# A change to a kernel

A Trainium2 kernel in raw Bass. Each change is traced through the code before it is run; then its result is given, and at the end why.

## The inputs

From the reference program:

~~~python
kernel_name = 'mk_gnn_ffn_d1_gnn_r8_6e35b1'
_drawn_inputs = setup_inputs
def setup_inputs(seed: int=0):
    np.random.seed(seed)
    _w = jnp.asarray
    def _rec_inputs():
        import jax
        import jax.numpy as jnp
        _gk = jax.random.key(seed)
        x = -0.0003019 + 1 * jax.random.normal(jax.random.fold_in(_gk, 1), (1250, 1024), jnp.float32)
        src = jax.random.randint(jax.random.fold_in(_gk, 2), (20000,), 0, 1250, jnp.int32)
        dst = jnp.minimum((1250 * jax.random.uniform(jax.random.fold_in(_gk, 3), (20000,)) ** 2.0).astype(jnp.int32), 9999)
        _o = jnp.argsort(dst, stable=True)
        src = src[_o]
        dst = dst[_o]
        return (x, src, dst)
    x, src, dst = _rec_inputs()
    def _L0_gnn_setup():
        import jax, jax.numpy as jnp
        import numpy as np
        N = 2500
        E = 40000
        D_IN = 1024
        D_OUT = 1024
        key = jax.random.key(seed)
        k1, k2, k3, k4 = jax.random.split(key, 4)
        x = jax.random.normal(k1, (N, D_IN), dtype=jnp.float32)
        edge_index = jax.random.randint(k2, (2, E), 0, N, dtype=jnp.int64)
        W = jax.random.normal(k3, (D_OUT, D_IN), dtype=jnp.float32) * (1.0 / np.sqrt(D_IN))
        b = jax.random.normal(k4, (D_OUT,), dtype=jnp.float32) * 0.01
        return {'x': x, 'edge_index': edge_index, 'W': W, 'b': b}
    _L0_gnn_all = _L0_gnn_setup()
    _L0_gnn_in = {k: v for k, v in _L0_gnn_all.items() if k in ('W', 'b')}
    del _L0_gnn_all
    def _L0_ffn_setup():
        import jax, jax.numpy as jnp
        import numpy as np
        EPS = 1e-05
        def _quantize(W):
            gamma = jnp.mean(jnp.abs(W))
            return jnp.clip(jnp.round(W / (gamma + EPS)), -1.0, 1.0)
        key = jax.random.key(seed)
        k_x, k_w1, k_b1, k_w2, k_b2 = jax.random.split(key, 5)
        n_embd = 1024
        d_ff = 4 * n_embd
        B, S = (4, 512)
        bound1 = 1.0 / np.sqrt(n_embd)
        bound2 = 1.0 / np.sqrt(d_ff)
        x = jax.random.normal(k_x, (B, S, n_embd), dtype=jnp.float32)
        W1 = jax.random.uniform(k_w1, (d_ff, n_embd), jnp.float32, -bound1, bound1)
        b1 = jax.random.uniform(k_b1, (d_ff,), jnp.float32, -bound1, bound1)
        W2 = jax.random.uniform(k_w2, (n_embd, d_ff), jnp.float32, -bound2, bound2)
        b2 = jax.random.uniform(k_b2, (n_embd,), jnp.float32, -bound2, bound2)
        return {'x': x, 'W1': W1, 'b1': b1, 'W2': W2, 'b2': b2}
    _L0_ffn_all = _L0_ffn_setup()
    _L0_ffn_in = {k: v for k, v in _L0_ffn_all.items() if k in ('W1', 'b1', 'W2', 'b2')}
    del _L0_ffn_all
    return {'x': x, 'src': src, 'dst': dst, 'L0_gnn_W': _L0_gnn_in['W'], 'L0_gnn_b': _L0_gnn_in['b'], 'L0_ffn_W1': _L0_ffn_in['W1'], 'L0_ffn_b1': _L0_ffn_in['b1'], 'L0_ffn_W2': _L0_ffn_in['W2'], 'L0_ffn_b2': _L0_ffn_in['b2']}
def setup_inputs(seed=0):
    import zlib
    import numpy as np
    out = dict(_drawn_inputs(seed))
    spreads = {}
    factors = {'L0_gnn_b': 7.337, 'L0_ffn_b1': 64.0, 'L0_ffn_b2': 64.0}
    for name, (base, spread) in spreads.items():
        noise = np.random.default_rng([zlib.crc32(name.encode()), seed]).standard_normal(out[name].shape)
        drawn = base * np.exp(spread * noise) if base else spread * noise
        out[name] = jnp.asarray(drawn.astype(out[name].dtype))
    for name, factor in factors.items():
        out[name] = (out[name] * factor).astype(out[name].dtype)
    return out
~~~

## The kernel

This version passes the check below. Parts that the changes do not touch are left out, as marked.

~~~python
from contextlib import ExitStack
import concourse.bass as bass
from concourse import mybir
F32 = mybir.dt.float32
F16 = mybir.dt.float16
BF16 = mybir.dt.bfloat16
F8 = mybir.dt.float8e4
I32 = mybir.dt.int32
ALU = mybir.AluOpType
ACT = mybir.ActivationFunctionType
AX = mybir.AxisListType
P = 128
NODES = 1250
EDGES = 20000
D = 1024
F = 4096
TILE = 125
NT = NODES // TILE
ET = EDGES // TILE
GROUP = 4
EG = ET // GROUP
KD = D // P
KF = F // P
HALF = D // 2
EPS = 1e-5
LNS = float(2 ** 10)
TOP = float(2 ** 14)
EXACT16 = 2048
DIGIT = 256.0
DIGIT_MAX = 127
EXPONENT = 0x7F800000
ROUND = 12582912.0
THIRD = 417
THIRDS = 3
COLS = THIRD * THIRDS
SLOT_S, SLOT_D = THIRD + 1, TILE + 1
SLOTS = 4 * GROUP
MAX_STEPS = EG // 2
SHIFT = NT * MAX_STEPS + 2 * NT
BLOCKS = ((0, 500), (500, 500), (1000, 250))
WCH = D
NCH = D * F // (P * WCH)
WG_LOADS = 4
WG_K = KD // WG_LOADS
WG_BEFORE = 3
RAW = 3
DEG_TILES = 16
DEG_CHUNKS = ET // DEG_TILES
DEG_RING = 6
A_WG = 2 * KD * NODES
A_SIZE = A_WG + 2 * KD * D
A_SRC = 4 * KD * TILE
A_DST = A_SRC + (SLOTS + 1) * SLOT_S
A_DIGITS = A_DST + SLOTS * SLOT_D + SLOTS % 2
B_H = 0
B_C = 2 * NT * D
B_CLO = B_C + NT * COLS
B_IOTA = B_CLO + NT * COLS // 2 + 1
B_IDX = B_IOTA + THIRD + 1
B_IOTA_DST = B_IDX + 2 * 4 * (ET + NT)
B_REST = B_IOTA_DST + TILE * GROUP
B_W2 = 0
B_HID = KF * D // 2
B_SIZE = B_HID + KF * 2 * BLOCKS[0][1]
TURN_BANK, H_BANK, C_BANK, SUM_BANK = 0, 2, 4, 7
AGG_BANKS = (4, 2)
UP_BANKS = (6, 7, 2, 3)
DOWN_BANKS = (4, 0)
def gnn_ffn(nc, x, src_t, dst_t, dst_g, wg_t, bg, w1_t, b1, w2_t, b2, out):
    ctx = ExitStack()
    with ctx:
        def sb(name, shape, dt):
            return ctx.enter_context(nc.sbuf_tensor(name, shape, dt))
        def sem(name):
            return ctx.enter_context(nc.semaphore(name))
# ... lines 76 to 81 left out
        brow = sb("brow", [P, D], F32)
        ident = sb("ident", [P, P], F32)
        ones = sb("ones", [P, P], F32)
        pcol = sb("pcol", [P, 1], F32)
        b1s = sb("b1s", [P, KF], F32)
        small = sb("small", [P, 96], F32)
        small_i = sb("small_i", [P, 4 * NT + 3], I32)
        ps = ctx.enter_context(nc.psum_tensor("ps", [P, 8, 512], F32))
        x1b = nc.dram_tensor("x1b", (NODES, D), F32).ap()
        ln_t = area_a[:, 0:A_WG].rearrange("p (s k n) -> p s k n", s=2, k=KD)
        ln_r = area_a[:, 0:A_SRC].rearrange("p (u s k n) -> p u s k n", u=2, s=2, k=KD)
        wg = area_a[:, A_WG:A_SIZE].rearrange("p (s k n) -> p s k n", s=2, k=KD)
        wg_junk = area_a[:, A_WG:A_SIZE].bitcast(BF16)
# ... lines 95 to 98 left out
        ct_lo = area_b[:, B_CLO:B_CLO + NT * COLS // 2].bitcast(F8).rearrange("p (j n) -> p j n", j=NT)
# ... lines 100 to 122 left out
        run = area_b[:, b_run:b_run + 8 * (NT + 1)].bitcast(F32).rearrange("p (a s t) -> p a s t", a=2, s=2)
        tile_start = area_b[:, b_run + 8 * (NT + 1):b_run + 8 * (NT + 1) + 2 * NT].bitcast(F32)
        idx_i = ev[:, 0, 0:2 * ET].bitcast(I32)
        idx_g = ev[:, 0, 2 * ET:2 * ET + EDGES // EG].bitcast(I32)
        src_hi = ev[:, 1, 0:ET]
        src_f = ev[:, 1, ET:2 * ET + NT]
        w2q = area_b[:, B_W2:B_HID].bitcast(F8).rearrange("p (f n) -> p f n", f=KF)
        hid = area_b[:, B_HID:B_SIZE].rearrange("p (f s n) -> p f s n", f=KF, s=2)
        def col(a, n=1):
            return small[:, a:a + n]
        edge_max, edge_min = col(0), col(1)
        rel_a, rel_b = col(2, NT), col(12, NT)
        votes, voted = col(22, 2 * NT), col(42, 2 * NT)
        deg, dinv = col(62, NT), col(72, NT)
        h_scale, out_scale = rel_a, rel_b
        peak, peak_all = col(82), col(83)
        deg_max = col(1)
        sumsq, root, bound, back = col(84, 3), col(87, 3), col(90, 3), col(93, 3)
# ... lines 141 to 145 left out
        part = sb("part", [P, 4], F32)
        wg_sq = sb("wg_sq", [P, WG_LOADS], F32)
        scal = sb("scal", [P, 16], F32)
        s_w = scal[:, 0:1]
        s_hq = scal[:, 1:2]
        s_hid = scal[:, 2:3]
        i_w, i_hq, i_hid = scal[:, 3:4], scal[:, 4:5], scal[:, 5:6]
        s_psum_h = scal[:, 6:7]
        s_psum_hid = scal[:, 7:8]
# ... lines 155 to 160 left out
        consts_done, table_done = sem("consts_done"), sem("table_done")
        squares_done, squares_in, squares_sum = sem("squares_done"), sem("squares_in"), sem("squares_sum")
        sumsq_done, root_done, scales_done = sem("sumsq_done"), sem("root_done"), sem("scales_done")
# ... lines 164 to 166 left out
        deg_done, deg_root, peak_in, peak_done, degrees_done = (
            sem("deg_done"), sem("deg_root"), sem("peak_in"), sem("peak_done"), sem("degrees_done"))
# ... lines 169 to 175 left out
        h_done, h_out, h_hi, h_ready = sem("h_done"), sem("h_out"), sem("h_hi"), sem("h_ready")
        h_scaled, wg_scaled = sem("h_scaled"), sem("wg_scaled")
        agg_done, x1_done, x1b_done = sem("agg_done"), sem("x1_done"), sem("x1b_done")
# ... lines 179 to 181 left out
        up_done, hid_hi = sem("up_done"), sem("hid_hi")
        up_free, relu_free = sem("up_free"), sem("relu_free")
        down_done, res_in, out_done = (
            sem("down_done"), [sem("res_in0"), sem("res_in1")], sem("out_done"))
        stored = [sem("stored0"), sem("stored1")]
        dve_step, parted, masked, moved = sem("dve_step"), sem("parted"), sem("masked"), sem("moved")
        def load_base(eng, t, s):
            return eng.value_load(small_i[0:1, s * NT + t:s * NT + t + 1], min_val=0, max_val=EG + SHIFT)
        def load_before(eng, t, s):
            a = 2 * NT + s * (NT + 1) + t
            return eng.value_load(small_i[0:1, a:a + 1], min_val=0, max_val=NT * MAX_STEPS)
        def load_peak(eng):
            a = 4 * NT + 2
            return eng.value_load(small_i[0:1, a:a + 1], min_val=0, max_val=EDGES + 1)
        def edge_tile(base, step, half):
            return nc.s_assert_within((base + step * 2 + (half - SHIFT)) * GROUP, 0, ET - GROUP,
                                      skip_runtime_bounds_check_because="first + 2 steps <= EG by the table")
        def passes_before(before, end, r):
            return before * (THIRDS - 1 - r) + end * r
        def norm(k, s):
            if k < NT:
                return ln_r[:, k % 2, s, :, :]
            return ln_t[:, s, :, (k - NT) * TILE:(k - NT + 1) * TILE]
        def relu_tile(u, number):
            return xn[:, u // 2, (u % 2) * HALF:(u % 2) * HALF + number].unsqueeze(1)
        SUMS = [7] * 4 + [6] * 6
        QUANTS = [3] * 8 + [2, 1]
        EARLY = sum(QUANTS)
        assert sum(SUMS) == 2 * NCH
        order = [("sum", n) for n in range(2 * NCH)] + [("quant", n) for n in range(2 * NCH)]
        place = {chunk: n for n, chunk in enumerate(order)}
        stages = [raw[:, r, :] for r in range(RAW)] + [spare, ev[:, 0, :], ev[:, 1, :]]
# ... lines 214 to 221 left out
        def chunk_src(n):
            w, m = n // NCH, n % NCH
            if w:
                return w2_t[m * P:(m + 1) * P, :]
            q, k = m // KD, m % KD
            return w1_t[k * P:(k + 1) * P, q * WCH:(q + 1) * WCH]
        def wait_chunk(eng, kind, n):
            at = place[kind, n]
            eng.wait_ge(raw_in[slot_of[at]], 16 * slot_use[at])
            return stages[slot_of[at]]
        def quantised(n):
            w, m = n // NCH, n % NCH
            if w:
                return w2q[:, m, :]
            q, k = m // KD, m % KD
            return w1q[:, k, q * WCH:(q + 1) * WCH]
        def BESIDE(f):
            return min(EARLY + 1 + -(-f * (2 * NCH - EARLY) // KF), 2 * NCH)
        block = ctx.enter_context(nc.Block())
        def store_out(sp, i):
            sp.wait_ge(out_done, i + 3)
            sp.dma_start(out[i * TILE:(i + 1) * TILE, :], ev[0:TILE, i % 2, :]).then_inc(stored[i % 2], 16)
        @block.sync
        def _(sp):
            sent = [0]
            def load_chunk():
                n = sent[0]
                if slot_last[n] is not None:
                    kind, last = order[slot_last[n]]
                    sp.wait_ge(w_summed if kind == "sum" else w_quant, last + 1)
                elif slot_of[n] > RAW:
                    sp.wait_ge(x1b_stored[slot_of[n] - RAW - 1], 16 * NT // 2)
                sp.dma_start(stages[slot_of[n]], chunk_src(order[n][1])).then_inc(raw_in[slot_of[n]], 16)
                sent[0] += 1
            def load_x(k):
                t = k % NT
                if 2 <= k < NT + 2:
                    sp.wait_ge(xn_done, k - 1)
                elif k >= NT + 2:
                    sp.wait_ge(x1_done, k - NT - 1)
                sp.dma_start(xt[0:TILE, k % 2, :], x[t * TILE:(t + 1) * TILE, :]).then_inc(x_in[k % 2], 16)
            sp.dma_start(idx_i[0:TILE, 0:ET], src_t).then_inc(edges_in, 16)
            sp.dma_start(idx_i[0:TILE, ET:2 * ET], dst_t).then_inc(edges_in, 16)
            sp.dma_start(idx_g[0:EG, :], dst_g).then_inc(edges_in, 16)
            for s in range(WG_LOADS):
                if s == 2:
# ... lines 268 to 271 left out
            sp.dma_start(brow[:, :], bg.partition_broadcast(P)).then_inc(bg_in, 16)
            sp.dma_start(b1s[:, :], b1).then_inc(b1_in, 16)
            load_x(1)
            for t in range(NT):
# ... lines 276 to 279 left out
                    load_x(NT + 1)
                for _ in range(SUMS[t]):
                    load_chunk()
            sp.wait_ge(h_out, NT)
            sp.dma_start(brow[:, :], b2.partition_broadcast(P)).then_inc(b2_in, 16)
            for i in range(NT):
                for _ in range(QUANTS[i]):
                    load_chunk()
                if i + 2 < NT:
                    load_x(NT + i + 2)
            for _ in range(2 * NCH - EARLY):
                load_chunk()
            for s in range(2):
                sp.wait_ge(x1b_stored[s], 16 * NT // 2)
            for i in range(NT):
                if i < 2:
                    sp.wait_ge(x1_done, NT)
                else:
                    sp.wait_ge(out_done, i + 1)
# ... lines 299 to 306 left out
        def _(pool):
            nc.gpsimd.iota(tile_start[:, :], pattern=[[TILE, NT]], base=0, channel_multiplier=0,
                           allow_small_or_imprecise_dtypes=True).then_inc(pcol_done, 1)
            nc.gpsimd.iota(pcol[:, :], pattern=[[1, 1]], base=0, channel_multiplier=1,
                           allow_small_or_imprecise_dtypes=True).then_inc(pcol_done, 1)
            nc.gpsimd.iota(iota[:, :], pattern=[[1, THIRD]], base=0, channel_multiplier=0,
                           allow_small_or_imprecise_dtypes=True).then_inc(iota_done, 1)
            nc.gpsimd.iota(iota_dst[:, :, :], pattern=[[1, TILE], [0, GROUP]], base=0, channel_multiplier=0,
                           allow_small_or_imprecise_dtypes=True)
            nc.gpsimd.iota(iota_rep[:, :, :], pattern=[[1, TILE], [0, DEG_TILES]], base=0, channel_multiplier=0,
                           allow_small_or_imprecise_dtypes=True).then_inc(iota_done, 1)
            pool.wait_ge(votes_in, 1)
            nc.gpsimd.partition_all_reduce(voted, votes, P, bass.bass_isa.ReduceOp.max).then_inc(votes_done, 1)
            pool.wait_ge(peak_in, 1)
            nc.gpsimd.partition_all_reduce(peak_all, peak, P, bass.bass_isa.ReduceOp.max).then_inc(peak_done, 1)
            for k in range(KD):
                pool.wait_ge(wg_hi_done, k + 1)
                nc.gpsimd.tensor_tensor(wg[:, 1, k, :], wg_raw[:, k, :], wg[:, 0, k, :],
                                        ALU.subtract).then_inc(wg_done, 1)
            def ln_low(k):
                pool.wait_ge(turned_hi, k + 1)
                nc.gpsimd.tensor_tensor(
                    norm(k, 1), xn[:, k % 2, 0:KD * TILE].rearrange("p (b n) -> p b n", b=KD),
                    norm(k, 0), ALU.subtract).then_inc(ln_done, 1)
            def h_parts(t):
                pool.wait_ge(h_scaled, t + 1)
                nc.gpsimd.tensor_copy(h[0:TILE, 0, t, :], ev[0:TILE, t % 2, :]).then_inc(h_hi, 1)
                pool.wait_ge(h_hi, t + 1)
                nc.gpsimd.tensor_tensor(h[0:TILE, 1, t, :], ev[0:TILE, t % 2, :], h[0:TILE, 0, t, :],
                                        ALU.subtract).then_inc(h_ready, 1)
            ln_low(0)
            pool.wait_ge(degrees_done, 1)
            largest = load_peak(pool)
            for t in range(NT):
                if t >= 1:
                    h_parts(t - 1)
                with pool.If(largest <= DIGIT_MAX):
                    pool.wait_ge(c_split, t + 1)
                    nc.gpsimd.tensor_tensor(digits[0:TILE, t % 2, 1, :], digits[0:TILE, t % 2, 1, :],
                                            ct[0:TILE, t, THIRD:2 * THIRD], ALU.subtract).then_inc(c_low, 1)
                if t + 1 < NT:
                    ln_low(t + 1)
            h_parts(NT - 1)
            pool.wait_ge(b2_in, 16)
            for i in range(NT):
                pool.wait_ge(xn_done, NT + i + 1)
                nc.gpsimd.tensor_tensor(ev[0:TILE, i % 2, :], ev[0:TILE, i % 2, :], brow[0:TILE, :],
                                        ALU.add).then_inc(x1b_done, 1)
                pool.wait_ge(x1b_done, i + 1)
                pool.dma_start(x1b[i * TILE:(i + 1) * TILE, :], ev[0:TILE, i % 2, :]).then_inc(x1b_stored[i % 2], 16)
                if i >= 1:
                    ln_low(NT + i - 1)
            ln_low(2 * NT - 1)
        @block.scalar
        def _(act):
            def ln_std(k):
                act.wait_ge(var_done, k + 1)
                nc.scalar.activation(std[0:TILE, k % 2:k % 2 + 1], mean_var[0:TILE, k % 2, 1:2], ACT.Sqrt,
                                     scale=LNS ** -2, bias=eps[0:TILE, :]).then_inc(std_done, 1)
            def ln_hi(k):
                act.wait_ge(turned, k + 1)
                turned_ps = ps[:, TURN_BANK:TURN_BANK + 2, 0:4 * TILE]
                nc.scalar.activation(xn[:, k % 2, 0:KD * TILE].rearrange("p (a n) -> p a n", a=2), turned_ps, ACT.Copy)
                if k == NT:
                    act.wait_ge(h_done, NT)
                nc.scalar.activation(norm(k, 0).rearrange("p (a b) n -> p a b n", a=2),
                                     turned_ps.rearrange("p a (b n) -> p a b n", b=4),
                                     ACT.Copy).then_inc(turned_hi, 1)
# ... lines 375 to 382 left out
            nc.scalar.activation(wg_junk[:, KD * D:KD * D + KF], b1s[:, :], ACT.Square,
                                 accum_out=part[:, 2:3]).then_inc(squares_done, 1)
            act.wait_ge(bg_in, 16)
            nc.scalar.activation(wg_junk[:, KD * D + KF:KD * D + KF + D], brow[:, :], ACT.Square,
                                 accum_out=part[:, 3:4]).then_inc(squares_done, 1)
            act.wait_ge(sumsq_done, 1)
            nc.scalar.activation(root, sumsq, ACT.Sqrt).then_inc(root_done, 1)
            ln_std(0)
            act.wait_ge(scales_done, 1)
            for k in range(KD):
                if k == WG_BEFORE:
# ... lines 394 to 401 left out
            ln_std(1)
            def sum_chunks(first, number):
                for n in range(first, first + number):
                    chunk = wait_chunk(act, "sum", n)
                    nc.scalar.activation(chunk, chunk, ACT.Abs,
                                         accum_out=wabs[:, n // NCH, n % NCH:n % NCH + 1]).then_inc(w_summed, 1)
            def h_scale_up(t):
                act.wait_ge(h_out, t + 1)
                nc.scalar.activation(ev[0:TILE, t % 2, :], ev[0:TILE, t % 2, :], ACT.Copy,
                                     scale=h_scale[0:TILE, t:t + 1]).then_inc(h_scaled, 1)
            act.wait_ge(hot_used, DEG_CHUNKS)
            act.wait_ge(degrees_done, 1)
            largest = load_peak(act)
            n = 0
            for t in range(NT):
# ... lines 417 to 429 left out
                with act.If(largest > DIGIT_MAX):
                    act.wait_ge(c_done, t + 1)
                    for r in range(THIRDS):
                        last = nc.scalar.activation(ct[0:TILE, t, r * THIRD:(r + 1) * THIRD],
                                                    ps[0:TILE, C_BANK + r, 0:THIRD], ACT.Copy)
                    last.then_inc(c_hi, 1)
                sum_chunks(n, SUMS[t])
                n += SUMS[t]
            h_scale_up(NT - 1)
            def signs(m):
                w = m // NCH
                if m == 0:
                    act.wait_ge(thr_done, 1)
                    act.wait_ge(h_done, NT)
                if m == NCH:
                    act.wait_ge(thr_done, 2)
                    act.wait_ge(agg_done, NT)
                nc.scalar.activation(quantised(m), wait_chunk(act, "quant", m), ACT.Sign,
                                     bias=thr[:, w:w + 1], saturate=False).then_inc(w_sign, 1)
# ... lines 449 to 457 left out
            def hid_high(before, f, u, number):
                act.wait_ge(up_done, before + 1)
                act.wait_ge(relu_free, before + 1)
                r = relu_tile(u, number)
                nc.scalar.activation(r, ps[:, UP_BANKS[u], 0:number].unsqueeze(1), ACT.Relu,
                                     scale=s_psum_hid, bias=b1s[:, bass.ds(f, 1)]).then_inc(up_free, 1)
                act.wait_ge(up_free, before + 5)
                nc.scalar.activation(hid[:, bass.ds(f, 1), 0, 0:number], r, ACT.Copy).then_inc(hid_hi, 1)
# ... lines 466 to 481 left out
        def _(dve):
            steps, parts = [0], [0]
            def settle(ins):
                steps[0] += 1
                ins.then_inc(dve_step, 1)
                dve.wait_ge(dve_step, steps[0])
# ... lines 488 to 507 left out
            def split(ins):
                ins.then_inc(parted, 1)
                parts[0] += 1
                dve.wait_ge(parted, parts[0])
            def ln_stats(k):
                s = k % 2
                if k < NT:
                    dve.wait_ge(x_in[s], 16 * (k // 2 + 1))
                    rows = xt[0:TILE, s, :]
                else:
                    rows = ev[0:TILE, s, :]
                for b in range(2):
                    last = nc.vector.bn_stats(stats[0:TILE, s, 6 * b:6 * b + 6], rows[:, b * HALF:(b + 1) * HALF])
                settle(last)
                nc.vector.bn_aggr(mean_var[0:TILE, s, :], stats[0:TILE, s, :]).then_inc(var_done, 1)
            def ln_apply(k):
                s = k % 2
                dve.wait_ge(std_done, k + 1)
                settle(nc.vector.reciprocal(rstd[0:TILE, s:s + 1], std[0:TILE, s:s + 1]))
                if k >= 2:
                    dve.wait_ge(ln_done, k - 1)
                rows = xt[0:TILE, s, :] if k < NT else ev[0:TILE, s, :]
                nc.vector.tensor_scalar(xn[0:TILE, s, :], rows, mean_var[0:TILE, s, 0:1], rstd[0:TILE, s:s + 1],
                                        ALU.subtract, ALU.mult).then_inc(xn_done, 1)
# ... lines 532 to 543 left out
            def degree_chunk(c):
                if c >= DEG_RING:
                    dve.wait_ge(hot_used, c - DEG_RING + 1)
                nc.vector.tensor_tensor(
                    hot_lo[0:TILE, c % DEG_RING, :, :], iota_rep[0:TILE, :, :],
                    src_lo[0:TILE, c * DEG_TILES:(c + 1) * DEG_TILES].unsqueeze(1).broadcast_to((TILE, TILE, DEG_TILES)),
                    ALU.is_equal).then_inc(hot_done, 1)
            def square_sums():
                dve.wait_ge(squares_done, WG_LOADS + 2)
                nc.vector.tensor_copy(part[:, 1:2], part[:, 2:3])
                nc.vector.tensor_reduce(part[:, 0:1], wg_sq[:, :], AX.X, ALU.add).then_inc(squares_in, 1)
            for c in range(DEG_CHUNKS):
                degree_chunk(c)
# ... lines 557 to 572 left out
            while shift <= NT:
                nc.vector.tensor_copy(run[:, 1 - a, :, 0:shift], run[:, a, :, 0:shift])
                settle(nc.vector.tensor_tensor(run[:, 1 - a, :, shift:NT + 1], run[:, a, :, shift:NT + 1],
                                               run[:, a, :, 0:NT + 1 - shift], ALU.add))
                a, shift = 1 - a, 2 * shift
            settle(nc.vector.tensor_scalar(first_group, first_group, float(SHIFT), None, ALU.add))
            settle(nc.vector.scalar_tensor_tensor(rel_b, rel_b, 2.0, first_group, ALU.mult, ALU.add))
            for s, first in ((0, first_group), (1, rel_b)):
                nc.vector.scalar_tensor_tensor(small_i[:, s * NT:(s + 1) * NT], run[:, a, s, 0:NT], -2.0, first,
                                               ALU.mult, ALU.add)
            nc.vector.tensor_copy(small_i[:, 2 * NT:4 * NT + 2].rearrange("p (s t) -> p s t", s=2),
                                  run[:, a, :, :]).then_inc(table_done, 1)
            square_sums()
            ln_stats(0)
            dve.wait_ge(squares_sum, 1)
            nc.vector.tensor_copy(sumsq[:, 0:2], ps[:, H_BANK + 1, 0:2])
            nc.vector.tensor_copy(sumsq[:, 2:3], part[:, 3:4]).then_inc(sumsq_done, 1)
            dve.wait_ge(root_done, 1)
            settle(nc.vector.scalar_tensor_tensor(root[:, 2:3], root[:, 0:1], D ** 0.5, root[:, 2:3],
                                                  ALU.mult, ALU.add))
            nc.vector.tensor_scalar(bound[:, 0:1], root[:, 0:1], 1e-30, None, ALU.max)
            nc.vector.tensor_scalar(bound[:, 1:2], root[:, 2:3], 1e-30, None, ALU.max)
            settle(nc.vector.tensor_scalar(bound[:, 2:3], root[:, 1:2], float(D), None, ALU.add))
            settle(nc.vector.tensor_scalar(bound.bitcast(I32), bound.bitcast(I32), EXPONENT, None,
                                           ALU.bitwise_and))
            settle(nc.vector.reciprocal(back, bound))
            nc.vector.tensor_scalar(scal[:, 0:3], back, TOP, None, ALU.mult)
            nc.vector.tensor_scalar(scal[:, 3:6], bound, 1.0 / TOP, None, ALU.mult)
            nc.vector.tensor_scalar(s_psum_h, bound[:, 0:1], 1.0 / (TOP * LNS), None, ALU.mult)
            settle(nc.vector.tensor_scalar(s_psum_hid, back[:, 2:3], TOP / LNS, None, ALU.mult))
            nc.vector.tensor_scalar(b1s[:, :], b1s[:, :], s_hid, None, ALU.mult).then_inc(scales_done, 1)
            ln_apply(0)
            settle(nc.vector.tensor_scalar(src_third[0:TILE, :], src_f[0:TILE, :], float(THIRD), None, ALU.is_ge))
            settle(nc.vector.tensor_scalar(src_col[0:TILE, :], src_f[0:TILE, :], 2.0 * THIRD, None, ALU.is_ge))
            nc.vector.tensor_scalar(src_value[0:TILE, :], src_third[0:TILE, :], 1.0 - 1.0 / DIGIT, 1.0 / DIGIT,
                                    ALU.mult, ALU.add)
            settle(nc.vector.tensor_tensor(src_third[0:TILE, :], src_third[0:TILE, :], src_col[0:TILE, :], ALU.add))
            settle(nc.vector.scalar_tensor_tensor(src_value[0:TILE, :], src_col[0:TILE, :], DIGIT - 1.0,
# ... lines 611 to 614 left out
            settle(nc.vector.tensor_scalar(deg[0:TILE, :], ps[0:TILE, SUM_BANK, 0:NT], 1.0, None, ALU.add))
            nc.vector.memset(peak, 0.0)
            settle(nc.vector.tensor_reduce(deg_max[0:TILE, :], deg[0:TILE, :], AX.X, ALU.max))
            nc.vector.tensor_copy(peak[0:TILE, :], deg_max[0:TILE, :]).then_inc(peak_in, 1)
            dve.wait_ge(peak_in, 1)
            dve.sem_inc(deg_done, 1)
            base = [load_base(dve, 0, s) for s in range(2)]
            end = [load_before(dve, 1, s) for s in range(2)]
            dve.wait_ge(peak_done, 1)
            nc.vector.tensor_copy(small_i[:, 4 * NT + 2:4 * NT + 3], peak_all).then_inc(degrees_done, 1)
            def weight_sum(w):
                dve.wait_ge(w_summed, NCH * (w + 1))
                nc.vector.tensor_reduce(part[:, w:w + 1], wabs[:, w, :], AX.X, ALU.add).then_inc(w_sum_in, 1)
            def threshold(w):
                dve.wait_ge(w_sum, w + 1)
                settle(nc.vector.tensor_scalar(thr[:, w:w + 1], ps[:, SUM_BANK, w:w + 1], 1.0 / (D * F), EPS,
                                               ALU.mult, ALU.add))
                nc.vector.tensor_scalar(thr[:, w:w + 1], thr[:, w:w + 1], 0.5, None, ALU.mult).then_inc(thr_done, 1)
            def h_leave(t):
                dve.wait_ge(h_done, t + 1)
                if t == 0:
                    dve.wait_ge(bg_in, 16)
                if t >= 2:
                    dve.wait_ge(h_ready, t - 1)
                for b in range(2):
                    last = nc.vector.scalar_tensor_tensor(
                        ev[0:TILE, t % 2, b * HALF:(b + 1) * HALF], ps[0:TILE, H_BANK + b, :], s_psum_h[0:TILE, :],
                        brow[0:TILE, b * HALF:(b + 1) * HALF], ALU.mult, ALU.add)
                last.then_inc(h_out, 1)
            def one_hots(base, start, end, s, waited):
                with dve.Fori(start, end) as step:
                    for v in range(2):
# ... lines 647 to 652 left out
                        for g in range(GROUP):
                            slot = (2 * s + v) * GROUP + g
                            last = nc.vector.tensor_scalar(one_src[0:TILE, slot, :], iota[0:TILE, :],
                                                           src_col[0:TILE, bass.ds(c + g, 1)],
                                                           src_value[0:TILE, bass.ds(c + g, 1)],
                                                           ALU.is_equal, ALU.mult)
                        last.then_inc(hot[s][v], 1)
            def self_hot(n):
                if n:
                    dve.wait_ge(self_used, n)
                nc.vector.tensor_scalar(one_self[0:TILE, :], iota[0:TILE, :], src_col[0:TILE, ET + t:ET + t + 1],
                                        src_value[0:TILE, ET + t:ET + t + 1],
                                        ALU.is_equal, ALU.mult).then_inc(self_done, 1)
            before = [0, 0]
            dve.wait_ge(degrees_done, 1)
            largest = load_peak(dve)
            for t in range(NT):
                if t:
                    dve.drain().then_inc(moved, 1)
                    dve.wait_ge(moved, 2 * t)
# ... lines 673 to 716 left out
                        nc.vector.tensor_tensor(ct_lo[0:TILE, t, r * THIRD:(r + 1) * THIRD],
                                                ps[0:TILE, C_BANK + r, 0:THIRD],
                                                ct[0:TILE, t, r * THIRD:(r + 1) * THIRD],
                                                ALU.subtract, saturate=False)
                dve.drain().then_inc(c_out, 1)
                if t + 1 < NT:
                    base = [load_base(dve, t + 1, s) for s in range(2)]
                    before, end = end, [load_before(dve, t + 2, s) for s in range(2)]
                if t + 2 < NT:
                    ln_apply(t + 2)
            h_leave(NT - 1)
            threshold(0)
            weight_sum(1)
            def quantise(m):
                w, chunk = m // NCH, stages[slot_of[place["quant", m]]]
                dve.wait_ge(w_sign, m + 1)
                nc.vector.scalar_tensor_tensor(quantised(m), chunk, thr[:, w:w + 1], quantised(m),
                                               ALU.is_gt, ALU.min, saturate=False).then_inc(w_quant, 1)
            m = 0
            for i in range(NT):
                dve.wait_ge(agg_done, i + 1)
                dve.wait_ge(x_in[i % 2], 16 * ((NT + i) // 2 + 1))
                if i >= 2:
                    dve.wait_ge(x1b_stored[i % 2], 16 * (i // 2))
                else:
                    dve.wait_ge(h_ready, NT - 1 + i)
                for b in range(2):
                    last = nc.vector.scalar_tensor_tensor(
                        ev[0:TILE, i % 2, b * HALF:(b + 1) * HALF], ps[0:TILE, AGG_BANKS[i % 2] + b, :],
                        out_scale[0:TILE, i:i + 1], xt[0:TILE, i % 2, b * HALF:(b + 1) * HALF], ALU.mult, ALU.add)
                last.then_inc(x1_done, 1)
                dve.wait_ge(x1_done, i + 1)
                ln_stats(NT + i)
                ln_apply(NT + i)
# ... lines 751 to 757 left out
            dve.sem_inc(out_done, 2)
            def hid_low(before, f, u, number):
                dve.wait_ge(hid_hi, before + 1)
                nc.vector.tensor_tensor(hid[:, bass.ds(f, 1), 1, 0:number], relu_tile(u, number),
                                        hid[:, bass.ds(f, 1), 0, 0:number], ALU.subtract).then_inc(relu_free, 1)
            for b, (first, number) in enumerate(BLOCKS):
# ... lines 764 to 776 left out
                for i in range(first // TILE, (first + number) // TILE):
# ... lines 778 to 783 left out
                    for c in range(2):
                        last = nc.vector.scalar_tensor_tensor(
                            ev[0:TILE, i % 2, c * HALF:(c + 1) * HALF], ps[0:TILE, DOWN_BANKS[i % 2] + c, :],
                            i_hid[0:TILE, :], xt[0:TILE, i % 2, c * HALF:(c + 1) * HALF], ALU.mult, ALU.add)
                    last.then_inc(out_done, 1)
        @block.tensor
        def _(pe):
# ... lines 791 to 794 left out
            for c in range(ET):
# ... lines 796 to 800 left out
                if c % DEG_TILES == DEG_TILES - 1:
                    last.then_inc(hot_used, 1)
                if chunk == DEG_CHUNKS - 3 and c % DEG_TILES == DEG_TILES - 1:
                    pe.wait_ge(squares_in, 1)
                    nc.tensor.matmul(ps[:, H_BANK + 1, 0:2], ones[:, :], part[:, 0:2], start=True,
                                     stop=True).then_inc(squares_sum, 1)
            def turn(k):
                pe.wait_ge(xn_done, k + 1)
                if k >= 1:
                    pe.wait_ge(turned_hi, k)
                for b in range(KD):
                    last = nc.tensor.transpose(ps[:, TURN_BANK + b // 4, (b % 4) * TILE:(b % 4 + 1) * TILE],
                                               xn[0:TILE, k % 2, b * P:(b + 1) * P], ident[0:TILE, 0:TILE])
                last.then_inc(turned, 1)
            turn(0)
            pe.wait_ge(table_done, 1)
            def first_product(t):
                pe.wait_ge(ln_done, t + 1)
                if t >= 1:
                    pe.wait_ge(h_out, t)
                for k in range(KD):
                    if t == 0:
                        pe.wait_ge(wg_done, k + 1)
                    for s, v in ((0, 0), (0, 1), (1, 0)):
                        for c in range(2):
                            last = nc.tensor.matmul(ps[0:TILE, H_BANK + c, :], ln_r[:, t % 2, s, k, :],
                                                    wg[:, v, k, c * HALF:(c + 1) * HALF],
                                                    start=(k == 0 and s == 0 and v == 0), stop=(k == KD - 1 and s == 1))
                last.then_inc(h_done, 1)
            before = [0, 0]
            end = [load_before(pe, 1, s) for s in range(2)]
            pe.wait_ge(degrees_done, 1)
            largest = load_peak(pe)
            def self_counts(n, bank):
                pe.wait_ge(self_done, n + 1)
                nc.tensor.matmul(ps[0:TILE, bank, 0:THIRD], ident16[0:TILE, 0:TILE], one_self[0:TILE, :],
                                 start=True, stop=False, skip_group_check=True).then_inc(self_used, 1)
            def edge_counts(start, end, s, waited, bank):
                with pe.Fori(start, end) as step:
                    for v in range(2):
                        pe.wait_ge(hot[s][v], waited + step + 1)
                        for g in range(GROUP):
                            slot = (2 * s + v) * GROUP + g
                            last = nc.tensor.matmul(ps[0:TILE, bank, 0:THIRD], one_dst[0:TILE, 2 * s + v, :, g],
                                                    one_src[0:TILE, slot, :], start=False, stop=False,
                                                    skip_group_check=True)
                        last.then_inc(hot_free[s][v], 1)
            for t in range(NT):
                with pe.If(largest <= DIGIT_MAX):
# ... lines 850 to 864 left out
                    first_product(0)
                if t + 1 < NT:
                    turn(t + 1)
                if t:
                    first_product(t)
                if t + 1 < NT:
                    before, end = end, [load_before(pe, t + 2, s) for s in range(2)]
            def weight_total(w):
                pe.wait_ge(w_sum_in, w + 1)
                nc.tensor.matmul(ps[:, SUM_BANK, w:w + 1], ones[:, :], part[:, w:w + 1], start=True,
                                 stop=True).then_inc(w_sum, 1)
            weight_total(0)
            def aggregate(i, counts, j, start, stop):
                for s in range(2):
                    for c in range(2):
                        last = nc.tensor.matmul(ps[0:TILE, AGG_BANKS[i % 2] + c, :],
                                                counts[0:TILE, j, i * TILE:(i + 1) * TILE],
                                                h[0:TILE, s, j, c * HALF:(c + 1) * HALF],
                                                start=(start and s == 0), stop=(stop and s == 1),
                                                skip_group_check=True)
                return last
            pe.wait_ge(c_hi, NT)
            pe.wait_ge(c_out, NT)
            for i in range(NT):
                if i == 1:
                    pe.wait_ge(h_out, NT)
                if i >= 2:
                    pe.wait_ge(x1_done, i - 1)
                for j in range(NT):
                    if i == 0:
                        pe.wait_ge(h_ready, j + 1)
                    last = aggregate(i, ct, j, j == 0, j == NT - 1)
                    if i == 1 and j == 2:
                        weight_total(1)
                    if j == NT - 2:
                        if i == 0:
                            pe.wait_ge(h_ready, NT)
                        with pe.If(largest > EXACT16):
                            for jj in range(NT):
                                aggregate(i, ct_lo, jj, False, False)
                last.then_inc(agg_done, 1)
                if i >= 1:
                    turn(NT + i - 1)
            for b, (first, number) in enumerate(BLOCKS):
                if b == 0:
                    pe.wait_ge(ln_done, NT + number // TILE)
                if b == 1:
                    pe.wait_ge(ln_done, 2 * NT)
                for f in range(KF):
                    pe.wait_ge(up_free, b * KF + f + 1)
                    if b == 0 and f == 2:
                        pe.wait_ge(x1_done, NT)
                    if b == 0 and f == 3:
                        turn(2 * NT - 1)
                    if b == 0 and f % (WCH // P) == 0:
                        pe.wait_ge(w_quant, KD * (f * P // WCH + 1))
                    for k in range(KD):
                        for s in range(2):
                            last = nc.tensor.matmul(ps[:, UP_BANKS[f % 4], 0:number], w1q[:, k, f * P:(f + 1) * P],
                                                    ln_t[:, s, k, first:first + number],
                                                    start=(k == 0 and s == 0), stop=(k == KD - 1 and s == 1))
                    last.then_inc(up_done, 1)
                if b == 0:
                    pe.wait_ge(w_quant, 2 * NCH - 4)
                tiles = range(first // TILE, (first + number) // TILE)
                for i in tiles:
# ... lines 931 to 933 left out
                    for f in range(KF):
# ... lines 935 to 938 left out
                        for s in range(2):
                            for c in range(2):
                                last = nc.tensor.matmul(ps[0:TILE, DOWN_BANKS[i % 2] + c, :],
# ... lines 942 to 944 left out
                                                        stop=(f == KF - 1 and s == 1))
                    last.then_inc(down_done, 1)
_INS = ["x", "src_t", "dst_t", "dst_g", "wg_t", "bg", "w1_t", "b1", "w2_t", "b2"]
def kernel(x, src, dst, L0_gnn_W, L0_gnn_b, L0_ffn_W1, L0_ffn_b1, L0_ffn_W2, L0_ffn_b2):
# ... lines 949 to 965 left out
    args = [nc.dram_tensor(n, arrays[n].shape, mybir.dt.from_np(arrays[n].dtype), kind="ExternalInput").ap()
            for n in _INS]
    out = nc.dram_tensor("out", (NODES, D), F32, kind="ExternalOutput").ap()
# ... lines 969 to 972 left out
~~~

## The check

Each version is built for the chip and then run in the instruction-level simulator with its race detector on. The run must end, and the outputs must be finite and agree with the reference within bounds. A version can fail by a data race, a semaphore race, a deadlock, NaN or inf, wrong values, a read of memory that it has not written, or a refusal by the build. The simulator fills memory that was never written with NaN and refuses most reads of bytes that still belong to an earlier tile.

## Change 1, to the kernel above

~~~diff
--- before.py
+++ after.py
@@ -36,6 +36,8 @@
 SLOT_S, SLOT_D = THIRD + 1, TILE + 1
 SLOTS = 4 * GROUP
 MAX_STEPS = EG // 2
+FIELD_BITS = 7
+FIELD = 2 ** FIELD_BITS
 SHIFT = NT * MAX_STEPS + 2 * NT
 BLOCKS = ((0, 500), (500, 500), (1000, 250))
 WCH = D
@@ -85,7 +87,7 @@
         pcol = sb("pcol", [P, 1], F32)
         b1s = sb("b1s", [P, KF], F32)
         small = sb("small", [P, 96], F32)
-        small_i = sb("small_i", [P, 4 * NT + 3], I32)
+        small_i = sb("small_i", [P, NT + 2], I32)
         ps = ctx.enter_context(nc.psum_tensor("ps", [P, 8, 512], F32))
         x1b = nc.dram_tensor("x1b", (NODES, D), F32).ap()
         ln_t = area_a[:, 0:A_WG].rearrange("p (s k n) -> p s k n", s=2, k=KD)
@@ -128,6 +130,7 @@
         src_f = ev[:, 1, ET:2 * ET + NT]
         w2q = area_b[:, B_W2:B_HID].bitcast(F8).rearrange("p (f n) -> p f n", f=KF)
         hid = area_b[:, B_HID:B_SIZE].rearrange("p (f s n) -> p f s n", f=KF, s=2)
+        entry = sb("entry", [P, NT + 1], F32)
         def col(a, n=1):
             return small[:, a:a + n]
         edge_max, edge_min = col(0), col(1)
@@ -185,14 +188,15 @@
             sem("down_done"), [sem("res_in0"), sem("res_in1")], sem("out_done"))
         stored = [sem("stored0"), sem("stored1")]
         dve_step, parted, masked, moved = sem("dve_step"), sem("parted"), sem("masked"), sem("moved")
-        def load_base(eng, t, s):
-            return eng.value_load(small_i[0:1, s * NT + t:s * NT + t + 1], min_val=0, max_val=EG + SHIFT)
-        def load_before(eng, t, s):
-            a = 2 * NT + s * (NT + 1) + t
-            return eng.value_load(small_i[0:1, a:a + 1], min_val=0, max_val=NT * MAX_STEPS)
+        def load_tile(eng, t):
+            entry = eng.value_load(small_i[0:1, t:t + 1], min_val=0, max_val=FIELD ** 2 * 4 * FIELD - 1)
+            return (eng.snap(entry >> 2 * FIELD_BITS, min_val=0, max_val=4 * FIELD - 1),
+                    [eng.snap((entry >> FIELD_BITS) & FIELD - 1, min_val=0, max_val=FIELD - 1),
+                     eng.snap(entry & FIELD - 1, min_val=0, max_val=FIELD - 1)])
+        def bases(eng, base, before, end):
+            return [base, eng.snap(base + end[0] * 2 - before[1] * 2, min_val=0, max_val=8 * FIELD)]
         def load_peak(eng):
-            a = 4 * NT + 2
-            return eng.value_load(small_i[0:1, a:a + 1], min_val=0, max_val=EDGES + 1)
+            return eng.value_load(small_i[0:1, NT + 1:NT + 2], min_val=0, max_val=EDGES + 1)
         def edge_tile(base, step, half):
             return nc.s_assert_within((base + step * 2 + (half - SHIFT)) * GROUP, 0, ET - GROUP,
                                       skip_runtime_bounds_check_because="first + 2 steps <= EG by the table")
@@ -204,7 +208,7 @@
             return ln_t[:, s, :, (k - NT) * TILE:(k - NT + 1) * TILE]
         def relu_tile(u, number):
             return xn[:, u // 2, (u % 2) * HALF:(u % 2) * HALF + number].unsqueeze(1)
-        SUMS = [7] * 4 + [6] * 6
+        SUMS = [7] * 6 + [6] * 3 + [4]
         QUANTS = [3] * 8 + [2, 1]
         EARLY = sum(QUANTS)
         assert sum(SUMS) == 2 * NCH
@@ -283,10 +287,10 @@
             sp.wait_ge(h_out, NT)
             sp.dma_start(brow[:, :], b2.partition_broadcast(P)).then_inc(b2_in, 16)
             for i in range(NT):
+                if 1 <= i < NT - 1:
+                    load_x(NT + i + 1)
                 for _ in range(QUANTS[i]):
                     load_chunk()
-                if i + 2 < NT:
-                    load_x(NT + i + 2)
             for _ in range(2 * NCH - EARLY):
                 load_chunk()
             for s in range(2):
@@ -349,13 +353,13 @@
             h_parts(NT - 1)
             pool.wait_ge(b2_in, 16)
             for i in range(NT):
+                if i >= 1:
+                    ln_low(NT + i - 1)
                 pool.wait_ge(xn_done, NT + i + 1)
                 nc.gpsimd.tensor_tensor(ev[0:TILE, i % 2, :], ev[0:TILE, i % 2, :], brow[0:TILE, :],
                                         ALU.add).then_inc(x1b_done, 1)
                 pool.wait_ge(x1b_done, i + 1)
                 pool.dma_start(x1b[i * TILE:(i + 1) * TILE, :], ev[0:TILE, i % 2, :]).then_inc(x1b_stored[i % 2], 16)
-                if i >= 1:
-                    ln_low(NT + i - 1)
             ln_low(2 * NT - 1)
         @block.scalar
         def _(act):
@@ -576,32 +580,12 @@
                                                run[:, a, :, 0:NT + 1 - shift], ALU.add))
                 a, shift = 1 - a, 2 * shift
             settle(nc.vector.tensor_scalar(first_group, first_group, float(SHIFT), None, ALU.add))
-            settle(nc.vector.scalar_tensor_tensor(rel_b, rel_b, 2.0, first_group, ALU.mult, ALU.add))
-            for s, first in ((0, first_group), (1, rel_b)):
-                nc.vector.scalar_tensor_tensor(small_i[:, s * NT:(s + 1) * NT], run[:, a, s, 0:NT], -2.0, first,
-                                               ALU.mult, ALU.add)
-            nc.vector.tensor_copy(small_i[:, 2 * NT:4 * NT + 2].rearrange("p (s t) -> p s t", s=2),
-                                  run[:, a, :, :]).then_inc(table_done, 1)
-            square_sums()
-            ln_stats(0)
-            dve.wait_ge(squares_sum, 1)
-            nc.vector.tensor_copy(sumsq[:, 0:2], ps[:, H_BANK + 1, 0:2])
-            nc.vector.tensor_copy(sumsq[:, 2:3], part[:, 3:4]).then_inc(sumsq_done, 1)
-            dve.wait_ge(root_done, 1)
-            settle(nc.vector.scalar_tensor_tensor(root[:, 2:3], root[:, 0:1], D ** 0.5, root[:, 2:3],
+            nc.vector.memset(entry[:, NT:NT + 1], 0.0)
+            settle(nc.vector.scalar_tensor_tensor(entry[:, 0:NT], run[:, a, 0, 0:NT], -2.0, first_group,
                                                   ALU.mult, ALU.add))
-            nc.vector.tensor_scalar(bound[:, 0:1], root[:, 0:1], 1e-30, None, ALU.max)
-            nc.vector.tensor_scalar(bound[:, 1:2], root[:, 2:3], 1e-30, None, ALU.max)
-            settle(nc.vector.tensor_scalar(bound[:, 2:3], root[:, 1:2], float(D), None, ALU.add))
-            settle(nc.vector.tensor_scalar(bound.bitcast(I32), bound.bitcast(I32), EXPONENT, None,
-                                           ALU.bitwise_and))
-            settle(nc.vector.reciprocal(back, bound))
-            nc.vector.tensor_scalar(scal[:, 0:3], back, TOP, None, ALU.mult)
-            nc.vector.tensor_scalar(scal[:, 3:6], bound, 1.0 / TOP, None, ALU.mult)
-            nc.vector.tensor_scalar(s_psum_h, bound[:, 0:1], 1.0 / (TOP * LNS), None, ALU.mult)
-            settle(nc.vector.tensor_scalar(s_psum_hid, back[:, 2:3], TOP / LNS, None, ALU.mult))
-            nc.vector.tensor_scalar(b1s[:, :], b1s[:, :], s_hid, None, ALU.mult).then_inc(scales_done, 1)
-            ln_apply(0)
+            settle(nc.vector.scalar_tensor_tensor(entry[:, :], entry[:, :], float(FIELD), run[:, a, 0, :], ALU.mult, ALU.add))
+            nc.vector.scalar_tensor_tensor(small_i[:, 0:NT + 1], entry[:, :], float(FIELD), run[:, a, 1, :],
+                                           ALU.mult, ALU.add).then_inc(table_done, 1)
             settle(nc.vector.tensor_scalar(src_third[0:TILE, :], src_f[0:TILE, :], float(THIRD), None, ALU.is_ge))
             settle(nc.vector.tensor_scalar(src_col[0:TILE, :], src_f[0:TILE, :], 2.0 * THIRD, None, ALU.is_ge))
             nc.vector.tensor_scalar(src_value[0:TILE, :], src_third[0:TILE, :], 1.0 - 1.0 / DIGIT, 1.0 / DIGIT,
@@ -618,10 +602,11 @@
             nc.vector.tensor_copy(peak[0:TILE, :], deg_max[0:TILE, :]).then_inc(peak_in, 1)
             dve.wait_ge(peak_in, 1)
             dve.sem_inc(deg_done, 1)
-            base = [load_base(dve, 0, s) for s in range(2)]
-            end = [load_before(dve, 1, s) for s in range(2)]
+            first_base, before = load_tile(dve, 0)
+            next_base, end = load_tile(dve, 1)
+            base = bases(dve, first_base, before, end)
             dve.wait_ge(peak_done, 1)
-            nc.vector.tensor_copy(small_i[:, 4 * NT + 2:4 * NT + 3], peak_all).then_inc(degrees_done, 1)
+            nc.vector.tensor_copy(small_i[:, NT + 1:NT + 2], peak_all).then_inc(degrees_done, 1)
             def weight_sum(w):
                 dve.wait_ge(w_summed, NCH * (w + 1))
                 nc.vector.tensor_reduce(part[:, w:w + 1], wabs[:, w, :], AX.X, ALU.add).then_inc(w_sum_in, 1)
@@ -663,7 +648,6 @@
                 nc.vector.tensor_scalar(one_self[0:TILE, :], iota[0:TILE, :], src_col[0:TILE, ET + t:ET + t + 1],
                                         src_value[0:TILE, ET + t:ET + t + 1],
                                         ALU.is_equal, ALU.mult).then_inc(self_done, 1)
-            before = [0, 0]
             dve.wait_ge(degrees_done, 1)
             largest = load_peak(dve)
             for t in range(NT):
@@ -720,8 +704,10 @@
                                                 ALU.subtract, saturate=False)
                 dve.drain().then_inc(c_out, 1)
                 if t + 1 < NT:
-                    base = [load_base(dve, t + 1, s) for s in range(2)]
-                    before, end = end, [load_before(dve, t + 2, s) for s in range(2)]
+                    following, before = next_base, end
+                    if t + 2 <= NT:
+                        next_base, end = load_tile(dve, t + 2)
+                    base = bases(dve, following, before, end)
                 if t + 2 < NT:
                     ln_apply(t + 2)
             h_leave(NT - 1)
@@ -828,7 +814,7 @@
                                                     start=(k == 0 and s == 0 and v == 0), stop=(k == KD - 1 and s == 1))
                 last.then_inc(h_done, 1)
             before = [0, 0]
-            end = [load_before(pe, 1, s) for s in range(2)]
+            _, end = load_tile(pe, 1)
             pe.wait_ge(degrees_done, 1)
             largest = load_peak(pe)
             def self_counts(n, bank):
@@ -868,7 +854,7 @@
                 if t:
                     first_product(t)
                 if t + 1 < NT:
-                    before, end = end, [load_before(pe, t + 2, s) for s in range(2)]
+                    before, end = end, load_tile(pe, t + 2)[1]
             def weight_total(w):
                 pe.wait_ge(w_sum_in, w + 1)
                 nc.tensor.matmul(ps[:, SUM_BANK, w:w + 1], ones[:, :], part[:, w:w + 1], start=True,
@@ -885,24 +871,30 @@
                 return last
             pe.wait_ge(c_hi, NT)
             pe.wait_ge(c_out, NT)
-            for i in range(NT):
-                if i == 1:
-                    pe.wait_ge(h_out, NT)
-                if i >= 2:
-                    pe.wait_ge(x1_done, i - 1)
-                for j in range(NT):
-                    if i == 0:
-                        pe.wait_ge(h_ready, j + 1)
+            def aggregate_tiles(i, tiles):
+                for j in tiles:
                     last = aggregate(i, ct, j, j == 0, j == NT - 1)
                     if i == 1 and j == 2:
                         weight_total(1)
                     if j == NT - 2:
-                        if i == 0:
-                            pe.wait_ge(h_ready, NT)
                         with pe.If(largest > EXACT16):
-                            for jj in range(NT):
+                            for jj in range(NT - 1):
                                 aggregate(i, ct_lo, jj, False, False)
-                last.then_inc(agg_done, 1)
+                    if j == NT - 1:
+                        last.then_inc(agg_done, 1)
+            for j in range(NT - 1):
+                pe.wait_ge(h_ready, j + 1)
+            aggregate_tiles(0, range(NT - 1))
+            pe.wait_ge(h_out, NT)
+            aggregate_tiles(1, range(NT - 1))
+            pe.wait_ge(h_ready, NT)
+            for i in range(NT):
+                if i >= 2:
+                    pe.wait_ge(x1_done, i - 1)
+                    aggregate_tiles(i, range(NT - 1))
+                with pe.If(largest > EXACT16):
+                    aggregate(i, ct_lo, NT - 1, False, False)
+                aggregate_tiles(i, [NT - 1])
                 if i >= 1:
                     turn(NT + i - 1)
             for b, (first, number) in enumerate(BLOCKS):
~~~

### Trace

1. The hunks, in order.
   - Constants: `FIELD_BITS = 7` and `FIELD = 128` are new.
   - `small_i` shrinks from 43 to `NT + 2` = 12 int32 columns.
   - `entry` is a new SBUF tensor, [P, 11] fp32, 44 bytes per partition.
   - `load_base` and `load_before` become `load_tile` and `bases`; `load_peak` reads column `NT + 1` = 11.
   - `SUMS` becomes `[7] * 6 + [6] * 3 + [4]`.
   - Sync: `load_x(NT + i + 1)` now comes before the quant loads of trip i, for i = 1..8.
   - Pool: `ln_low(NT + i - 1)` moves ahead of the x1b add.
   - Vector, table: 26 lines go, from the old `small_i` writes through `ln_apply(0)`; 6 lines come, which pack `entry` into `small_i`.
   - Vector, later: the loads of base, before and end, the peak column, and the initial `before`.
   - Tensor: `load_tile` calls, and the aggregation loop cut into `aggregate_tiles` with the last h tile held back.

2. Constants. 42 + 18 + 4 = 64, and `NCH` = 1024 · 4096 / (128 · 1024) = 32, so `assert sum(SUMS) == 2 * NCH` holds. `NT` = 10, `ET` = 160, `EG` = 40, `MAX_STEPS` = 20, `SHIFT` = 200 + 20 = 220.

3. Does the packed entry lose bits? It is (base · 128 + run_a) · 128 + run_b. The base is at most `EG + SHIFT` = 260, below 512, so the entry stays below 2^23, exact in fp32. A run field above 127 would spill, and the old bound was 200. But the steps cover 40 groups in pairs, with overlap at tile borders, so about 20 plus a few per tile at most; 127 is not reached on this data. Decode: `&` binds looser than `-`, so `& FIELD - 1` masks with 127. Column 10 has base 0 from the memset and carries only the runs, which is what `load_tile(pe, t + 2)` at t = 8 takes. The fields fit.

4. Does `bases` match the old second base? Old: 2·rel_b + first_group − 2·run_b[t]. New: first_group − 2·run_a[t] + 2·run_a[t+1] − 2·run_b[t]. These agree if rel_b holds the step count of half 0 for tile t. The lines that fill rel_b and run are left out (557-572), so that equality is not shown. For t = 9 nothing is loaded past column 10: the guard is `t + 2 <= NT`, at t = 8 giving 10. Indices stay inside.

5. The removed vector block: which signals go with it? In the old text it held:
   - `square_sums()`, the only printed call; its body ends in `.then_inc(squares_in, 1)`.
   - `ln_stats(0)`, which ends in `var_done`.
   - `dve.wait_ge(squares_sum, 1)` and the sumsq copies, ending in `.then_inc(sumsq_done, 1)`.
   - `dve.wait_ge(root_done, 1)` and the scale chain, ending in `.then_inc(scales_done, 1)`.
   - `ln_apply(0)`, which ends in `xn_done`.

   Is the block put back elsewhere? Every `+` line of the diff was gone through in step 1; none has `square_sums`, `ln_stats(0)`, `sumsq`, `scales_done` or `ln_apply(0)`. The hunk headers confirm it: the table hunk starts at old 576 / new 580 and goes from 32 lines to 12, and the next starts at old 618 / new 602, a shift of −16 = 4 − 20. Nothing was inserted between. Unprinted lines are unchanged text; lines 557-572 and 611-614 could hold a second call only if the old kernel ran the computation twice, which the single-count waits of 1 do not suggest.

6. Who waits on those signals, and does any wait come before the end?
   - Tensor: in the degree loop, at `chunk == DEG_CHUNKS - 3`. `DEG_CHUNKS` = 160 / 16 = 10, so after chunk 7 (c = 127) it does `pe.wait_ge(squares_in, 1)`. With `square_sums` only defined and never called, `squares_in` stays 0.
   - Scalar: after its squares, `act.wait_ge(sumsq_done, 1)`. This stays 0 too. Next would come `ln_std(0)`, waiting on `var_done` 1, and `act.wait_ge(scales_done, 1)`.
   - Tensor later: `turn(0)` waits for `xn_done` 1, which `ln_apply(0)` used to give.

7. The state run by hand. Vector issues chunks 0..9; chunk 9 needs `hot_used` ≥ 9 − 6 + 1 = 4. Tensor raises `hot_used` to 8 after chunk 7, so vector gets through all ten and writes the table. Tensor stops at `squares_in`; chunks 8 and 9 never multiply and `hot_used` stays at 8. Vector's next printed step reads `ps[0:TILE, SUM_BANK, 0:NT]` for `deg`; the wait before it lies in lines 611-614, left out, presumably on the degree totals. Even if vector passed there, none of its later printed lines increments `squares_in` or `sumsq_done`. Pool's `ln_low(0)` needs `turned_hi` 1 from scalar, which is stuck. Could sync break the knot? It only moves data and raises DMA semaphores. No engine can release the tensor or scalar queue.

8. Could something else fail earlier? `small_i` is loaded only after `table_done` on the tensor side; vector loads column 0 after its own `peak_in` wait, after the packing write. `entry` column 10 is memset before the full-width read, with a settled instruction between, whose wait on `dve_step` comes before that read. `small_i` column 11 is written before `degrees_done`, on which every `load_peak` waits. No printed operand breaks a hardware rule, so a refusal is not indicated.

9. The later hunks, briefly, though never reached. Tile 1 starts into banks 2 and 3 after `pe.wait_ge(h_out, NT)`, so `h_leave` has finished reading them. `weight_total(1)` at i = 1, j = 2 needs `weight_sum(1)`, which follows `h_leave(9)` and `threshold(0)` with no aggregation before it. Pool's moved `ln_low(NT + i - 1)` needs the turn issued after `agg_done` of trip i, which needs only `x1_done` i − 1 and `xn_done` NT + i; that orders without a cycle. Sync's `load_x(NT + i + 1)` waits for `x1_done` i, reached by vector trip i − 1. These parts hold together.

10. Weighing. The packing and the aggregation reorder trace clean apart from unprinted lines. The dropped block leaves `squares_in`, `sumsq_done` and `scales_done` with no incrementer, on every schedule. The forecast is that the tensor queue stops after degree chunk 7 and the scalar queue at `sumsq_done`, before any value is wrong: a deadlock.

Verdict before the run: it deadlocks (chance of passing: 2 in 100).

### Result

The version deadlocked.

~~~text
DeadlockException: Deadlock detected!
simulate(): machine quiescent with 60 timeline(s) still parked — deadlock:
  core 0 I-15684: parked on SemWait { wait: SyncWait { sync_type: semaphore, id: 123, ant_name: Some("squares_in"), wait_mode: sem_ge_imm, wait_value: Some(1), wait_reg: None }, receive_overhead_ns: 29 }
  core 0 I-15
~~~

## Trying a fix

Step 5 found this fault, and steps 6 and 7 follow it to the message's `squares_in` wait for 1: the removed block held the only call of `square_sums()`. The message is cut after its first parked entry. A repair must supply the whole block after the `table_done` write, because `sumsq_done`, `scales_done`, `var_done` and `xn_done` lost their increments too.

~~~diff
--- before.py
+++ after.py
@@ -587,4 +587,24 @@
             nc.vector.scalar_tensor_tensor(small_i[:, 0:NT + 1], entry[:, :], float(FIELD), run[:, a, 1, :],
                                            ALU.mult, ALU.add).then_inc(table_done, 1)
+            square_sums()
+            ln_stats(0)
+            dve.wait_ge(squares_sum, 1)
+            nc.vector.tensor_copy(sumsq[:, 0:2], ps[:, H_BANK + 1, 0:2])
+            nc.vector.tensor_copy(sumsq[:, 2:3], part[:, 3:4]).then_inc(sumsq_done, 1)
+            dve.wait_ge(root_done, 1)
+            settle(nc.vector.scalar_tensor_tensor(root[:, 2:3], root[:, 0:1], D ** 0.5, root[:, 2:3],
+                                                  ALU.mult, ALU.add))
+            nc.vector.tensor_scalar(bound[:, 0:1], root[:, 0:1], 1e-30, None, ALU.max)
+            nc.vector.tensor_scalar(bound[:, 1:2], root[:, 2:3], 1e-30, None, ALU.max)
+            settle(nc.vector.tensor_scalar(bound[:, 2:3], root[:, 1:2], float(D), None, ALU.add))
+            settle(nc.vector.tensor_scalar(bound.bitcast(I32), bound.bitcast(I32), EXPONENT, None,
+                                           ALU.bitwise_and))
+            settle(nc.vector.reciprocal(back, bound))
+            nc.vector.tensor_scalar(scal[:, 0:3], back, TOP, None, ALU.mult)
+            nc.vector.tensor_scalar(scal[:, 3:6], bound, 1.0 / TOP, None, ALU.mult)
+            nc.vector.tensor_scalar(s_psum_h, bound[:, 0:1], 1.0 / (TOP * LNS), None, ALU.mult)
+            settle(nc.vector.tensor_scalar(s_psum_hid, back[:, 2:3], TOP / LNS, None, ALU.mult))
+            nc.vector.tensor_scalar(b1s[:, :], b1s[:, :], s_hid, None, ALU.mult).then_inc(scales_done, 1)
+            ln_apply(0)
             settle(nc.vector.tensor_scalar(src_third[0:TILE, :], src_f[0:TILE, :], float(THIRD), None, ALU.is_ge))
             settle(nc.vector.tensor_scalar(src_col[0:TILE, :], src_f[0:TILE, :], 2.0 * THIRD, None, ALU.is_ge))
~~~

The block returns to its old place between the table and the `src_third` lines, so `squares_in`, `sumsq_done`, `var_done`, `scales_done` and `xn_done` get their increments in the old order. It adds no tensor and no register load. The packed table, the second base that `bases` forms and the split aggregation run past this point for the first time; the left-out lines behind `rel_b` are the main risk. A pass is the likelier outcome. Chance of passing: 86 in 100.

The patched version passed the check.

The run confirms that restoring the block ends the deadlock, and the packed table and split aggregation pass with it. The patched version was not run on a chip. The patch cures the fault and gives up only the block's deletion; no hunk was tested alone.

The cause's "lost their increments too" is too wide: `ln_stats(NT + i)` and `ln_apply(NT + i)` still raise `var_done` and `xn_done`. Its "must supply the whole block after the `table_done` write" is too strict about the place: no instruction of the block reads the table.

## Why change 1 failed

The rule comes from the code: a wait for 1 on a semaphore that nothing increments cannot be met, and a helper that is defined but not called increments nothing. Before the change, the call stood in the vector queue directly behind the table write.

A chip would be harmed too (not run): the engines there synchronise only through semaphores, and the Trainium skill's page on debugging hangs lists unsatisfiable semaphore waits as a cause of hangs.

The trace in hindsight. The forecast was right. Step 5 decided it by searching the added lines for the deleted calls; step 6 named the very wait in the message.

False steps:
- Step 1, "26 lines go" and "6 lines come": the hunk removes 25 and adds 5, which is the 32 to 12 of its header.
- Step 7, "Vector's next printed step reads" `deg`: the `src_third`, `src_col` and `src_value` instructions come first.
- Step 9, "needs only": `turn(NT+i-1)` also waits for `turned_hi` NT+i-1.

Steps 3 and 4 rested on the left-out lines that first fill `run` and `rel_b` (the loop that sums `run` is printed), and step 3's step count was a guess. The patched version keeps that packing and passes, so the result bears out both for the tested inputs. Step 7's view of lines 611-614 was also a guess.

To carry over. When a change deletes or rewrites a block, list every semaphore increment and helper call among the deleted lines and find each one again in the new text, or see that no remaining wait needs it, since a helper that is still defined signals nothing if it is no longer called.
